# Order of the prologue loads and of the staging buffers in the fused adaLN, oscillator-scan and FFN layer kernel

A Trainium2 kernel in Tile, reviewed for correctness before it was run.

## The reference

~~~python
import numpy as np
import jax
import jax.numpy as jnp
def _softmax(x, axis=-1):
    return jax.nn.softmax(x, axis=axis)
def _gelu(x):
    return jax.nn.gelu(x, approximate=True)
def _silu(x):
    return jax.nn.silu(x)
def _sigmoid(x):
    return jax.nn.sigmoid(x)
def _layernorm(x, axis=-1, eps=1e-05):
    m = jnp.mean(x, axis=axis, keepdims=True)
    v = jnp.var(x, axis=axis, keepdims=True)
    return (x - m) / jnp.sqrt(v + eps)
def _scatter_add(tgt, idx, src, axis=0):
    return tgt.at[idx].add(src)
def _segment_sum(src, seg, n):
    return jax.ops.segment_sum(src, seg, n)
kernel_name = 'mk_adaln_d1_jaxref_r2_c5599c'
def setup_inputs(seed: int=0):
    np.random.seed(seed)
    _w = jnp.asarray
    def _L0_attn_setup():
        import jax, jax.numpy as jnp
        import numpy as np
        DT = 0.01
        OMEGA_MAX = 100.0
        key = jax.random.key(seed)
        ks = jax.random.split(key, 7)
        B, T, D, M = (4, 2048, 512, 64)
        N = 2 * M
        u = jax.random.normal(ks[0], (B, T, D), dtype=jnp.float32)
        W_omega = jax.random.normal(ks[1], (M, D), dtype=jnp.float32) * 0.02
        b_omega = jnp.ones((M,), dtype=jnp.float32)
        W_zeta = jax.random.normal(ks[2], (M, D), dtype=jnp.float32) * 0.02
        b_zeta = jnp.zeros((M,), dtype=jnp.float32)
        W_B = jax.random.normal(ks[3], (N, D), dtype=jnp.float32) * (0.1 / np.sqrt(D))
        b_B = jnp.zeros((N,), dtype=jnp.float32)
        C = jax.random.normal(ks[4], (D, N), dtype=jnp.float32) * 0.01
        D_mat = jax.random.normal(ks[5], (D, D), dtype=jnp.float32) * 0.01
        return dict(u=u, W_omega=W_omega, b_omega=b_omega, W_zeta=W_zeta, b_zeta=b_zeta, W_B=W_B, b_B=b_B, C=C, D_mat=D_mat)
    _L0_attn_in = _L0_attn_setup()
    def _L0_ffn_setup():
        import jax, jax.numpy as jnp
        import numpy as np
        DIM = 512
        def _reference_tuple_inner(x, W_r, W_k, W_v, mu_r, mu_k):
            B, T, C = x.shape
            x_prev = jnp.concatenate([jnp.zeros((B, 1, C), x.dtype), x[:, :-1, :]], axis=1)
            xr = mu_r * x + (1.0 - mu_r) * x_prev
            xk = mu_k * x + (1.0 - mu_k) * x_prev
            r = jax.nn.sigmoid(jnp.einsum('btc,dc->btd', xr, W_r))
            k = jnp.einsum('btc,dc->btd', xk, W_k)
            k_act = jnp.square(jax.nn.relu(k))
            out = r * jnp.einsum('btc,dc->btd', k_act, W_v)
            new_state = x[:, -1, :]
            return (out, new_state)
        key = jax.random.key(seed)
        ks = jax.random.split(key, 6)
        B, T, C = (8, 1024, DIM)
        x = jax.random.normal(ks[0], (B, T, C), dtype=jnp.float32)
        s = 1.0 / np.sqrt(C)
        W_r = jax.random.uniform(ks[1], (C, C), jnp.float32, -s, s)
        W_k = jax.random.uniform(ks[2], (C, C), jnp.float32, -s, s)
        W_v = jax.random.uniform(ks[3], (C, C), jnp.float32, -s, s)
        mu_r = jax.random.uniform(ks[4], (C,), jnp.float32)
        mu_k = jax.random.uniform(ks[5], (C,), jnp.float32)
        return {'x': x, 'W_r': W_r, 'W_k': W_k, 'W_v': W_v, 'mu_r': mu_r, 'mu_k': mu_k}
    _L0_ffn_in = _L0_ffn_setup()
    _L0_c = _w((lambda *s: np.random.randn(*s).astype(np.float32) * 0.05)(4, 512))
    _L0_wmod = _w((lambda *s: np.random.randn(*s).astype(np.float32) * 0.05)(512, 6 * 512) * 512 ** (-0.5))
    _d = {'L0_attn_u': _L0_attn_in['u'], 'L0_attn_W_omega': _L0_attn_in['W_omega'], 'L0_attn_b_omega': _L0_attn_in['b_omega'], 'L0_attn_W_zeta': _L0_attn_in['W_zeta'], 'L0_attn_b_zeta': _L0_attn_in['b_zeta'], 'L0_attn_W_B': _L0_attn_in['W_B'], 'L0_attn_b_B': _L0_attn_in['b_B'], 'L0_attn_C': _L0_attn_in['C'], 'L0_attn_D_mat': _L0_attn_in['D_mat'], 'L0_ffn_W_r': _L0_ffn_in['W_r'], 'L0_ffn_W_k': _L0_ffn_in['W_k'], 'L0_ffn_W_v': _L0_ffn_in['W_v'], 'L0_ffn_mu_r': _L0_ffn_in['mu_r'], 'L0_ffn_mu_k': _L0_ffn_in['mu_k'], 'L0_c': _L0_c, 'L0_wmod': _L0_wmod}
    _x0 = _d['L0_attn_u']
    _d['L0_attn_u'] = jax.random.normal(jax.random.fold_in(jax.random.key(seed), 1), (4, 2048, 512), dtype=_x0.dtype)
    del _x0
    return _d
def reference(L0_attn_u, L0_attn_W_omega, L0_attn_b_omega, L0_attn_W_zeta, L0_attn_b_zeta, L0_attn_W_B, L0_attn_b_B, L0_attn_C, L0_attn_D_mat, L0_ffn_W_r, L0_ffn_W_k, L0_ffn_W_v, L0_ffn_mu_r, L0_ffn_mu_k, L0_c, L0_wmod):
    def _L0_attn_ref(u, W_omega, b_omega, W_zeta, b_zeta, W_B, b_B, C, D_mat):
        import jax, jax.numpy as jnp
        import numpy as np
        DT = 0.01
        OMEGA_MAX = 100.0
        B, T, D = u.shape
        M = W_omega.shape[0]
        omega = jax.nn.softplus(jnp.einsum('btd,md->btm', u, W_omega) + b_omega)
        omega = jnp.clip(omega, 0.0001, OMEGA_MAX)
        zeta = jax.nn.sigmoid(jnp.einsum('btd,md->btm', u, W_zeta) + b_zeta)
        A = omega * omega
        S = 1.0 / (1.0 + DT * DT * A)
        d = 1.0 - zeta
        F = jnp.einsum('btd,nd->btn', u, W_B) + b_B
        def step(x, inp):
            A_t, S_t, d_t, F_t = inp
            z = x[:, :M]
            y = x[:, M:]
            z_new = d_t * (S_t * z - DT * A_t * S_t * y)
            y_new = d_t * (DT * S_t * z + S_t * y)
            x_new = jnp.concatenate([z_new, y_new], axis=-1) + F_t
            return (x_new, x_new)
        x0 = jnp.zeros((B, 2 * M), dtype=u.dtype)
        tm = lambda a: jnp.swapaxes(a, 0, 1)
        _, xs = jax.lax.scan(step, x0, (tm(A), tm(S), tm(d), tm(F)))
        xs = jnp.swapaxes(xs, 0, 1)
        y = jnp.einsum('btn,dn->btd', xs, C) + jnp.einsum('bte,de->btd', u, D_mat)
        return y
    def _L0_ffn_ref(x, W_r, W_k, W_v, mu_r, mu_k):
        import jax, jax.numpy as jnp
        import numpy as np
        DIM = 512
        def _reference_tuple_inner(x, W_r, W_k, W_v, mu_r, mu_k):
            B, T, C = x.shape
            x_prev = jnp.concatenate([jnp.zeros((B, 1, C), x.dtype), x[:, :-1, :]], axis=1)
            xr = mu_r * x + (1.0 - mu_r) * x_prev
            xk = mu_k * x + (1.0 - mu_k) * x_prev
            r = jax.nn.sigmoid(jnp.einsum('btc,dc->btd', xr, W_r))
            k = jnp.einsum('btc,dc->btd', xk, W_k)
            k_act = jnp.square(jax.nn.relu(k))
            out = r * jnp.einsum('btc,dc->btd', k_act, W_v)
            new_state = x[:, -1, :]
            return (out, new_state)
        return _reference_tuple_inner(x, W_r, W_k, W_v, mu_r, mu_k)[0]
    x = L0_attn_u
    mod = (_silu(L0_c) @ L0_wmod).reshape(L0_c.shape[0], 6, 1, -1)
    sa, ca, ga, sb, cb, gb = (mod[:, 0], mod[:, 1], mod[:, 2], mod[:, 3], mod[:, 4], mod[:, 5])
    ga = (2 * (ga >= 0) - 1) * jnp.maximum(jnp.abs(ga), 0.25)
    gb = (2 * (gb >= 0) - 1) * jnp.maximum(jnp.abs(gb), 0.25)
    h = _layernorm(x, axis=-1) * (1 + ca) + sa
    x = x + ga * _L0_attn_ref(h, L0_attn_W_omega, L0_attn_b_omega, L0_attn_W_zeta, L0_attn_b_zeta, L0_attn_W_B, L0_attn_b_B, L0_attn_C, L0_attn_D_mat)
    h = _layernorm(x, axis=-1) * (1 + cb) + sb
    x = x + gb * _L0_ffn_ref(h, L0_ffn_W_r, L0_ffn_W_k, L0_ffn_W_v, L0_ffn_mu_r, L0_ffn_mu_k)
    return x
_drawn_inputs = setup_inputs
def setup_inputs(seed=0):
    import zlib
    import numpy as np
    out = dict(_drawn_inputs(seed))
    spreads = {'L0_attn_b_omega': (1.0, 0.6), 'L0_attn_b_zeta': (0.0, 0.8), 'L0_attn_b_B': (0.0, 0.8)}
    factors = {'L0_attn_W_omega': 8.0,
     'L0_attn_W_zeta': 8.0,
     'L0_attn_W_B': 8.0,
     'L0_attn_C': 8.0,
     'L0_ffn_W_r': 8.0,
     'L0_ffn_W_k': 3.042,
     'L0_ffn_W_v': 2.768,
     'L0_ffn_mu_r': 8.0,
     'L0_ffn_mu_k': 5.032}
    for name, (base, spread) in spreads.items():
        noise = np.random.default_rng([zlib.crc32(name.encode()), seed]).standard_normal(out[name].shape)
        drawn = base * np.exp(spread * noise) if base else spread * noise
        out[name] = jnp.asarray(drawn.astype(out[name].dtype))
    for name, factor in factors.items():
        out[name] = (out[name] * factor).astype(out[name].dtype)
    return out
~~~

## The kernel before

This version deadlocked:

~~~text
DeadlockException: Deadlock detected!
Tile xs_0_3_151 (needed by I-152, InstDMACopy from kernel.py::89) is waiting for a slot of tag 'x' of pool 'p3' (bufs=3); all of that tag's slots are held by xs_0_0_134, xs_0_1_140, xs_0_2_146.
If the tiles on a line above must be live at the same time, raise bufs= for their tag or give some of them another tag.
  line 728, in kernel: with _tile.TileContext(nc) as tc:
~~~

~~~python
from contextlib import ExitStack
import concourse.bass as bass
import concourse.tile as tile
from concourse import mybir
from concourse.bass import ts
from concourse.masks import make_identity
from concourse._compat import with_exitstack
F32 = mybir.dt.float32
AF = mybir.ActivationFunctionType
ALU = mybir.AluOpType
PSUM = bass.MemoryType.PSUM
DRAM = bass.MemoryType.DRAM
DT = 0.01
OMEGA_MIN = 0.0001
OMEGA_MAX = 100.0
GATE_MIN = 0.25
EPS = 1e-5
P = 128
B, T, D, M = 4, 2048, 512, 64
KC = D // P
W = 256
NT = W // P
Q = B // 2
L = 8
NB = T // W
NCH = W // L
QC = Q * NCH
class Unit:
    def __init__(self, i):
        self.s, self.b = divmod(i, B)
        self.t0 = self.s * W
        self.tag = f"{self.s}_{self.b}"
@with_exitstack
def adaln_layer_kernel(ctx: ExitStack, tc: tile.TileContext, x, x_t, c_t, wmod, w_gate, w_b, b_gate, b_f, c_mat, d_mat,
                       w_r, w_k, w_v, mu_r, mu_k, out):
    nc = tc.nc
    const = ctx.enter_context(tc.tile_pool(name="const", bufs=1))
    dram = ctx.enter_context(tc.tile_pool(name="dram", bufs=1, space=DRAM))
    ident = const.tile([P, P], F32, name="ident")
    make_identity(nc, ident)
    ctx.enter_context(tc.manual_schedule())
    ones = const.tile([P, P], F32, name="ones")
    neg_half = const.tile([P, NT], F32, name="neg_half")
    start = const.tile([P, 2, Q], F32, name="start")
    mod = const.tile([P, 5, KC, B], F32, name="mod")
    gb = const.tile([P, KC, B], F32, name="gb")
    d0 = const.tile([P, B, D], F32, name="d0")
    cg = const.tile([P, B, D], F32, name="cg")
    dg = const.tile([P, B, KC, D], F32, name="dg")
    wgb = const.tile([P, B, KC, 4 * M], F32, name="wgb")
    wvb = const.tile([P, B, KC, D], F32, name="wvb")
    bias = const.tile([P, 2, B], F32, name="bias")
    rs = const.tile([P, B, T // P], F32, name="rs")
    now_f = const.tile([P, B, 2, KC], F32, name="now_f")
    prev_f = const.tile([P, B, 2, KC], F32, name="prev_f")
    first_f = const.tile([P, B, 2, KC], F32, name="first_f")
    carry = const.tile([P, B, KC], F32, name="carry")
    wr = const.tile([P, KC, D], F32, name="wr")
    wk = const.tile([P, KC, D], F32, name="wk")
    bcol = const.tile([P, 2], F32, name="bcol")
    mus = const.tile([P, 2, KC], F32, name="mus")
    omus = const.tile([P, 2, KC], F32, name="omus")
    ct = const.tile([P, KC, B], F32, name="ct")
    sig = const.tile([P, KC, B], F32, name="sig")
    st = const.tile([P, KC, B], F32, name="st")
    p1 = ctx.enter_context(tc.tile_pool(name="p1", bufs=1))
    p2 = ctx.enter_context(tc.tile_pool(name="p2", bufs=2))
    p3 = ctx.enter_context(tc.tile_pool(name="p3", bufs=3))
    ps1 = ctx.enter_context(tc.tile_pool(name="ps1", bufs=1, space=PSUM))
    ps2 = ctx.enter_context(tc.tile_pool(name="ps2", bufs=2, space=PSUM))
    ps3 = ctx.enter_context(tc.tile_pool(name="ps3", bufs=3, space=PSUM))
    def load_transposed(u):
        t = p3.tile([P, KC, W], F32, tag="xt", name=f"xt_{u.tag}")
        for n in range(NT):
            nc.sync.dma_start(t[:, :, ts(n, P)], x_t[u.b, u.t0 // P + n])
        return t
    def tile_stats(src, mv, name):
        stats = p2.tile([P, 6], F32, tag="stats", name=f"stats_{name}")
        nc.vector.bn_stats(stats, src)
        nc.vector.bn_aggr(mv, stats)
    pre_of, f_of, y_of = {}, {}, {}
    class Gates:
        def __init__(self, unit):
            self.u = unit
            self.r = rs[:, unit.b, unit.t0 // P : unit.t0 // P + NT]
        def load_pair(self):
            t = p3.tile([P, NT, D], F32, tag="x", name=f"xs_{self.u.tag}")
            u = self.u
            nc.sync.dma_start(t, x[u.b, u.t0 : u.t0 + W, :].rearrange("(n p) d -> p n d", p=P))
            self.xs = [t[:, n, :] for n in range(NT)]
        def load(self):
            self.xs = []
            for n in range(NT):
                t = p3.tile([P, D], F32, tag="xs", name=f"xs_{self.u.tag}_{n}")
                nc.sync.dma_start(t, x[self.u.b, self.u.t0 + n * P : self.u.t0 + (n + 1) * P, :])
                self.xs.append(t)
        def norm(self):
            tag = self.u.tag
            mv = p2.tile([P, NT, 2], F32, tag="mv", name=f"mv_a{tag}")
            for n in range(NT):
                tile_stats(self.xs[n], mv[:, n, :], f"a{tag}_{n}")
            var = p2.tile([P, NT], F32, tag="var", name=f"var_{tag}")
            nc.vector.tensor_scalar_add(var, mv[:, :, 1], EPS)
            nc.gpsimd.tensor_tensor(self.r, var, neg_half, ALU.pow)
        def send(self):
            self.row = dram.tile([W], F32, tag=f"st{self.u.tag}", name=f"st_{self.u.tag}")
            nc.sync.dma_start(self.row.rearrange("(n p) -> p n", p=P), self.r)
        def load_t(self):
            self.xt = load_transposed(self.u)
        def spread(self):
            self.bc = p2.tile([P, W], F32, tag="bc", name=f"bc_{self.u.tag}")
            nc.sync.dma_start(self.bc, self.row.unsqueeze(0).broadcast_to([P, W]))
        def diagonal(self):
            self.diag = p3.tile([P, D], F32, tag="xs", name=f"diag_{self.u.tag}")
            for n in range(NT):
                nc.vector.tensor_scalar_mul(self.diag[:, ts(n, P)], ident, self.r[:, n : n + 1])
        def spread_now(self):
            self.bc = p2.tile([P, W], F32, tag="bc", name=f"bc_{self.u.tag}")
            pb = ps3.tile([P, W], F32, tag="px", name=f"pb_{self.u.tag}")
            for n in range(NT):
                nc.tensor.matmul(pb[:, ts(n, P)], ones, self.diag[:, ts(n, P)], start=True, stop=True)
            nc.scalar.copy(self.bc, pb)
        def project(self):
            u = self.u
            s, b = u.s, u.b
            if s not in pre_of:
                pre_of[s] = p2.tile([P, 2, L, Q, NCH], F32, tag="pre", name=f"pre_{s}")
                f_of[s] = p2.tile([P, 2, L, Q, NCH], F32, tag="f", name=f"f_{s}")
            self.pg = ps1.tile([P, 2, W], F32, tag="pg", name=f"pg_{u.tag}")
            for i in range(2):
                for k in range(KC):
                    nc.tensor.matmul(
                        self.pg[:, i, :], wgb[:, b, k, ts(i, P)], self.xt[:, k, :], start=(k == 0), stop=(k == KC - 1)
                    )
        def hand_over(self):
            u = self.u
            s, b = u.s, u.b
            g = p1.tile([P, 2, W], F32, tag="g", name=f"g_{u.tag}")
            nc.vector.tensor_mul(g, self.pg, self.bc.unsqueeze(1).broadcast_to([P, 2, W]))
            q, hs = b // 2, slice((b % 2) * M, (b % 2) * M + M)
            for i, dst in enumerate((pre_of[s], f_of[s])):
                for j in range(2):
                    src = slice(j * M, j * M + M)
                    nc.scalar.activation(
                        dst[hs, j, :, q, :].rearrange("p l c -> p c l"),
                        g[src, i, :].rearrange("p (c l) -> p c l", l=L),
                        AF.Identity,
                        bias=bias[src, i, b : b + 1],
                    )
    def scan(s):
        env = {}
        def soften_act():
            pre = env["pre"] = pre_of[s]
            env["f"] = f_of[s]
            o, z = (pre[:, j].rearrange("p l q c -> p (l q c)") for j in range(2))
            t = env["t"] = p1.tile([P, Q * W], F32, tag="soft", name=f"soft_{s}")
            nc.scalar.activation(t, o, AF.Abs)
            nc.scalar.activation(t, t, AF.Exp, scale=-1.0)
            nc.scalar.activation(z, z, AF.Exp)
            nc.scalar.activation(t, t, AF.Ln, bias=1.0)
        def soften(lo, hi):
            pre, t = env["pre"], env["t"][:, lo:hi]
            o, z = (pre[:, j].rearrange("p l q c -> p (l q c)")[:, lo:hi] for j in range(2))
            nc.vector.scalar_tensor_tensor(o, o, 0.0, t, ALU.max, ALU.add)
            nc.vector.tensor_scalar(o, o, OMEGA_MIN, OMEGA_MAX, ALU.max, ALU.min)
            nc.vector.scalar_tensor_tensor(o, o, DT, o, ALU.mult, ALU.mult)
            nc.vector.tensor_scalar(t, o, DT, 1.0, ALU.mult, ALU.add)
            nc.vector.scalar_tensor_tensor(z, z, 1.0, t, ALU.add, ALU.mult)
            nc.vector.reciprocal(z, z)
        def at(name, kind, l):
            return env[name][:, kind, l].rearrange("p q c -> p (q c)")
        def both(l):
            return env["f"][:, :, l].rearrange("p i q c -> p i (q c)")
        cols = []
        def chunk_step(l):
            new = p2.tile([P, 2, 3, QC], F32, tag="new", name=f"new_{s}_{l}")
            gl, al = at("pre", 0, l), at("pre", 1, l)
            if l == 0:
                nc.scalar.copy(new[:, 0, 0], al)
                nc.scalar.copy(new[:, 1, 1], al)
                nc.scalar.copy(new[:, :, 2], both(0))
                nc.vector.tensor_scalar_mul(new[:, 1, 0], al, DT)
                nc.vector.scalar_tensor_tensor(new[:, 0, 1], al, -1.0, gl, ALU.mult, ALU.mult)
                cols.append(new)
                return
            prev = cols[-1]
            uv = p1.tile([P, 2, 3, QC], F32, tag="uv", name=f"uv_{s}_{l}")
            gv = p1.tile([P, 3, QC], F32, tag="gv", name=f"gv_{s}_{l}")
            nc.vector.tensor_mul(
                uv.rearrange("p i j n -> p (i j) n"),
                prev.rearrange("p i j n -> p (i j) n"),
                al.unsqueeze(1).broadcast_to([P, 6, QC]),
            )
            nc.vector.tensor_mul(gv, uv[:, 1], gl.unsqueeze(1).broadcast_to([P, 3, QC]))
            nc.vector.scalar_tensor_tensor(new[:, 1], uv[:, 0], DT, uv[:, 1], ALU.mult, ALU.add)
            nc.vector.tensor_sub(new[:, 0], uv[:, 0], gv)
            nc.vector.tensor_add(new[:, :, 2, :], new[:, :, 2, :], both(l))
            cols.append(new)
        levels = []
        def join(v):
            if v == 0:
                levels.append(cols[-1])
            low = levels[-1].rearrange("p i j (n two) -> p i j n two", two=2)
            n = QC >> (v + 1)
            early, late = low[:, :, :, :, 0], low[:, :, :, :, 1]
            up = p1.tile([P, 2, 3, n], F32, tag=f"up{v}", name=f"up_{s}_{v}")
            tmp = p1.tile([P, 2, 3, QC // 2], F32, tag="uptmp", name=f"uptmp_{s}_{v}")[:, :, :, :n]
            for i, dst in enumerate((up, tmp)):
                nc.vector.tensor_mul(
                    dst,
                    early[:, i].unsqueeze(1).broadcast_to([P, 2, 3, n]),
                    late[:, :, i, :].unsqueeze(2).broadcast_to([P, 2, 3, n]),
                )
            nc.vector.tensor_add(
                up.rearrange("p i j n -> p (i j) n"),
                up.rearrange("p i j n -> p (i j) n"),
                tmp.rearrange("p i j n -> p (i j) n"),
            )
            nc.vector.tensor_add(up[:, :, 2, :], up[:, :, 2, :], late[:, :, 2, :])
            levels.append(up)
        def apply(dst, m, state, n):
            pr = p1.tile([P, 2, 2, QC // 2], F32, tag="pr", name=f"pr_{s}_{n}_{len(levels)}")[:, :, :, :n]
            nc.vector.tensor_mul(pr, m[:, :, 0:2], state.unsqueeze(1).broadcast_to([P, 2, 2, n]))
            nc.vector.tensor_add(pr[:, :, 0, :], pr[:, :, 0, :], pr[:, :, 1, :])
            nc.vector.tensor_add(dst, pr[:, :, 0, :], m[:, :, 2])
        def fall_start():
            sts = env["sts"] = p1.tile([P, 2, QC], F32, tag="sts", name=f"sts_{s}")
            sc = sts.rearrange("p i (q c) -> p i q c", q=Q)
            nc.vector.tensor_copy(sc[:, :, :, 0], start)
            apply(start, levels.pop(), sc[:, :, :, 0], Q)
        def fall():
            m = levels.pop().rearrange("p i j (n two) -> p i j n two", two=2)[:, :, :, :, 0]
            n = QC >> (len(levels) + 1)
            step = QC // n
            by = env["sts"].rearrange("p i (n r) -> p i n r", r=step)
            apply(by[:, :, :, step // 2], m, by[:, :, :, 0], n)
        def state_step(l):
            prev = env["sts"] if l == 0 else both(l - 1)
            now = both(l)
            uv = p1.tile([P, 2, QC], F32, tag="uv2", name=f"uv2_{s}_{l}")
            uf = p1.tile([P, 2, QC], F32, tag="uf2", name=f"uf2_{s}_{l}")
            gv = p1.tile([P, QC], F32, tag="gv2", name=f"gv2_{s}_{l}")
            nc.vector.tensor_mul(uv, prev, at("pre", 1, l).unsqueeze(1).broadcast_to([P, 2, QC]))
            nc.vector.tensor_mul(gv, uv[:, 1], at("pre", 0, l))
            nc.vector.tensor_add(uf, uv, now)
            nc.vector.tensor_sub(now[:, 0], uf[:, 0], gv)
            nc.vector.scalar_tensor_tensor(now[:, 1], uv[:, 0], DT, uf[:, 1], ALU.mult, ALU.add)
        def by_batch():
            y_of[s] = p2.tile([P, B, W], F32, tag="y", name=f"y_{s}")
            for q in range(Q):
                for i in range(2):
                    t = env["pre"][:, i].rearrange("p l q c -> p (l q c)")[:, ts(q, W)]
                    nc.scalar.copy(t.rearrange("p (c l) -> p l c", l=L), env["f"][:, i, :, q, :])
                    for r in range(2):
                        nc.sync.dma_start(y_of[s][ts(i, M), 2 * q + r, :], t[ts(r, M), :])
        depth = NCH.bit_length() - 1
        return (
            [(soften_act, 0), None]
            + [(lambda h=h: soften(h * W, (h + 1) * W), 3.5) for h in range(2)]
            + [(lambda l=l: chunk_step(l), 1.5 if l else 0.7) for l in range(L)]
            + [(lambda v=v: join(v), 1.0) for v in range(depth)]
            + [(fall_start, 0.8)]
            + [(fall, 0.6) for v in range(depth)]
            + [(lambda l=l: state_step(l), 1.25) for l in range(L)]
            + [None, (by_batch, 0)]
        )
    class Finish:
        def __init__(self, unit):
            self.u, self.tag = unit, f"c{unit.tag}"
        def load(self):
            u = self.u
            self.x = p3.tile([P, NT, D], F32, tag="x", name=f"x_{u.tag}")
            nc.sync.dma_start(self.x, x[u.b, u.t0 : u.t0 + W, :].rearrange("(n p) d -> p n d", p=P))
            self.h = load_transposed(u)
        def shift(self):
            xt = self.x
            nc.gpsimd.tensor_tensor(xt, xt, d0[:, self.u.b, :].unsqueeze(1).broadcast_to([P, NT, D]), ALU.add)
        def direct(self, n):
            u = self.u
            pd = ps3.tile([P, D], F32, tag="px", name=f"pd_{self.tag}_{n}")
            for k in range(KC):
                nc.tensor.matmul(pd, self.h[:, k, ts(n, P)], dg[:, u.b, k, :], start=(k == 0), stop=(k == KC - 1))
            return pd
        def add_direct(self, n, pd):
            u, xt = self.u, self.x[:, n, :]
            r = rs[:, u.b, u.t0 // P + n : u.t0 // P + n + 1]
            nc.vector.scalar_tensor_tensor(xt, pd, r, xt, ALU.mult, ALU.add)
        def early(self):
            for n in range(NT):
                self.add_direct(n, self.direct(n))
            self.has_direct = True
        has_direct = False
        def attend(self, between):
            xt, u = self.x, self.u
            mv = p2.tile([P, NT, 2], F32, tag="mv", name=f"mv_{self.tag}")
            for n in range(NT):
                pd = None if self.has_direct else self.direct(n)
                pc = ps3.tile([P, D], F32, tag="px", name=f"pc_{self.tag}_{n}")
                nc.tensor.matmul(pc, y_of[u.s][:, u.b, ts(n, P)], cg[:, u.b, :], start=True, stop=True)
                if pd is not None:
                    self.add_direct(n, pd)
                nc.vector.tensor_add(xt[:, n, :], xt[:, n, :], pc)
                tile_stats(xt[:, n, :], mv[:, n, :], f"{self.tag}_{n}")
                if n == 0:
                    between()
            rstd = p2.tile([P, NT], F32, tag="rstd", name=f"rstd_{self.tag}")
            nmr = p2.tile([P, NT], F32, tag="nmr", name=f"nmr_{self.tag}")
            nc.vector.tensor_scalar_add(rstd, mv[:, :, 1], EPS)
            nc.vector.tensor_scalar_mul(nmr, mv[:, :, 0], -1.0)
            nc.gpsimd.tensor_tensor(rstd, rstd, neg_half, ALU.pow)
            nc.gpsimd.tensor_tensor(nmr, nmr, rstd, ALU.mult)
            self.xn = p1.tile([P, NT, D], F32, tag="xn", name=f"xn_{self.tag}")
            for n in range(NT):
                nc.scalar.activation(
                    self.xn[:, n, :], xt[:, n, :], AF.Identity, bias=nmr[:, n : n + 1], scale=rstd[:, n : n + 1]
                )
        def mix(self, between):
            xn, b = self.xn, self.u.b
            mixed = self.mixed = p1.tile([P, 2, KC, W], F32, tag="mixed", name=f"mixed_{self.tag}")
            edge = p2.tile([P, 2, KC], F32, tag="edge", name=f"edge_{self.tag}")
            if self.u.s == 0:
                nc.gpsimd.tensor_copy(edge, first_f[:, b])
            else:
                nc.gpsimd.tensor_tensor(
                    edge, prev_f[:, b], carry[:, b, :].unsqueeze(1).broadcast_to([P, 2, KC]), ALU.mult
                )
            pts = []
            for g in range(KC // 2):
                pt = ps2.tile([P, 2, W], F32, tag="pt", name=f"pt_{self.tag}_{g}")
                for j in range(2):
                    for n in range(NT):
                        nc.tensor.transpose(pt[:, j, ts(n, P)], xn[:, n, ts(2 * g + j, P)], ident)
                pts.append(pt)
            for i in (1, 0):
                for k in (0, 2, 1, 3):
                    pt, m = pts[k // 2][:, k % 2, :], mixed[:, i, k, :]
                    nc.scalar.activation(
                        m, pt, AF.Identity, bias=mod[:, 2, k, b : b + 1], scale=now_f[:, b, i, k : k + 1]
                    )
                    nc.vector.scalar_tensor_tensor(
                        m[:, 1:], pt[:, : W - 1], prev_f[:, b, i, k : k + 1], m[:, 1:], ALU.mult, ALU.add
                    )
                nc.gpsimd.tensor_tensor(mixed[:, i, :, 0], mixed[:, i, :, 0], edge[:, i, :], ALU.add)
                if i == 1:
                    between()
            for g, pt in enumerate(pts):
                nc.vector.tensor_copy(carry[:, b, 2 * g : 2 * g + 2], pt[:, :, W - 1])
        def key(self):
            mixed = self.mixed
            act = self.act = p1.tile([P, KC, W], F32, tag="act", name=f"act_{self.tag}")
            for e in range(KC // 2):
                pk = ps2.tile([P, 2, W], F32, tag="pm", name=f"pk_{self.tag}_{e}")
                for j in range(2):
                    for k in range(KC):
                        nc.tensor.matmul(
                            pk[:, j, :], wk[:, k, ts(2 * e + j, P)], mixed[:, 1, k, :],
                            start=(k == 0), stop=(k == KC - 1),
                        )
                a = act[:, 2 * e : 2 * e + 2, :]
                nc.scalar.activation(a, pk, AF.Relu)
                nc.scalar.activation(a, a, AF.Square)
        def receptance(self):
            mixed = self.mixed
            self.r = []
            for n in range(NT):
                pr = ps2.tile([P, D], F32, tag="pm", name=f"pr_{self.tag}_{n}")
                for k in range(KC):
                    nc.tensor.matmul(pr, mixed[:, 0, k, ts(n, P)], wr[:, k, :], start=(k == 0), stop=(k == KC - 1))
                r = p2.tile([P, D], F32, tag="r", name=f"r_{self.tag}_{n}")
                nc.scalar.activation(r, pr, AF.Sigmoid)
                self.r.append(r)
        def value(self, between):
            act, xt, u = self.act, self.x, self.u
            for n in range(NT):
                pv = ps2.tile([P, D], F32, tag="pm", name=f"pv_{self.tag}_{n}")
                for k in range(KC):
                    nc.tensor.matmul(pv, act[:, k, ts(n, P)], wvb[:, u.b, k, :], start=(k == 0), stop=(k == KC - 1))
                r = self.r[n]
                nc.vector.tensor_mul(r, pv, r)
                nc.vector.tensor_add(r, r, xt[:, n, :])
                nc.sync.dma_start(out[u.b, u.t0 + n * P : u.t0 + (n + 1) * P, :], r)
                if n == 0:
                    between()
    fin = [Finish(Unit(i)) for i in range(NB * B)]
    gts = [Gates(Unit(i)) for i in range(NB * B)]
    def wmod_to(dst, j, pieces=1):
        for h in range(pieces):
            n = KC // pieces
            nc.sync.dma_start(
                dst[:, h * n : (h + 1) * n, :],
                wmod[h * n * P : (h + 1) * n * P, ts(j, D)].rearrange("(k p) n -> p k n", p=P),
            )
        return dst
    nc.sync.dma_start(ct, c_t.rearrange("(k p) b -> p k b", p=P))
    wm_ca = wmod_to(wvb[:, 0], 1, pieces=4)
    wraw = p1.tile([P, KC, 2, 2 * M], F32, tag="xn", name="wraw")
    for i, src in enumerate((w_gate, w_b)):
        nc.scalar.dma_start(wraw[:, :, i, :], src.rearrange("(k p) n -> p k n", p=P))
    nc.scalar.dma_start(bcol[:, 0], b_gate.rearrange("j m -> (j m)"))
    nc.scalar.dma_start(bcol[:, 1], b_f.rearrange("j m -> (j m)"))
    dm = [
        p2.tile([P, KC // 2, D], F32, tag="y", name="dm0"),
        p1.tile([P, KC // 2, D], F32, tag="act", name="dm1"),
    ]
    room = p2.tile([P, 2, D], F32, tag="y", name="room")
    craw, mag = room[:, 0, :], room[:, 1, :]
    nc.vector.memset(ones, 1.0)
    nc.vector.memset(neg_half, -0.5)
    nc.vector.memset(start, 0.0)
    nc.scalar.activation(sig, ct, AF.Sigmoid)
    nc.vector.tensor_mul(st, ct, sig)
    for h in range(2):
        nc.scalar.dma_start(dm[h], d_mat[h * D // 2 : (h + 1) * D // 2, :].rearrange("(k p) n -> p k n", p=P))
    nc.scalar.dma_start(craw, c_mat)
    for i, mu in enumerate((mu_r, mu_k)):
        nc.scalar.dma_start(mus[:, i, :], mu.rearrange("(k p) -> p k", p=P))
    wn = p1.tile([P, KC, D], F32, tag="mixed", name="wn")
    nc.scalar.dma_start(wn, w_v.rearrange("(k p) n -> p k n", p=P))
    gts[0].load_pair()
    wm_sa = wmod_to(wvb[:, 2], 0)
    gts[0].load_t()
    gts[1].load_pair()
    wm_ga = wmod_to(wvb[:, 1], 2)
    gts[1].load_t()
    gts[2].load_pair()
    gts[2].load_t()
    gts[3].load_pair()
    wm_cb = wmod_to(wvb[:, 0], 4)
    def mod_rows(wm, j):
        pr = ps2.tile([P, D], F32, tag="pm", name=f"pmod{j}")
        for k in range(KC):
            nc.tensor.matmul(pr[:B, :], st[:, k, :], wm[:, k, :], start=(k == 0), stop=(k == KC - 1))
        return pr
    def mod_row(pr, j, plus):
        row = p2.tile([P, D], F32, tag="r", name=f"mrow{j}")
        nc.scalar.activation(row[:B, :], pr[:B, :], AF.Identity, bias=float(plus))
        return row
    def mod_cols(row, j, dst):
        pt = ps2.tile([P, KC, B], F32, tag="pt", name=f"pmt{j}")
        for k in range(KC):
            nc.tensor.transpose(pt[:, k, :], row[:B, ts(k, P)], ident[:B, :B])
        nc.vector.tensor_copy(dst, pt)
    def broadcast_rows(dst, rows, name):
        there = dram.tile([B, D], F32, tag=name, name=name)
        nc.gpsimd.dma_start(there, rows)
        nc.gpsimd.dma_start(dst, there.unsqueeze(0).broadcast_to([P, B, D]))
    def shared_weights(b):
        pw = ps3.tile([P, 4 * M], F32, tag="px", name=f"pw{b}")
        for k in range(KC):
            nc.tensor.matmul(
                pw, mod[:, 4, k, b : b + 1].broadcast_to([P, P]), wraw[:, k].rearrange("p i n -> p (i n)"),
                start=(k == 0), stop=(k == KC - 1),
            )
        for k in range(KC):
            nc.vector.scalar_tensor_tensor(
                wgb[:, b, k, :], wraw[:, k].rearrange("p i n -> p (i n)"), mod[:, 1, k, b : b + 1], pw,
                ALU.mult, ALU.subtract,
            )
    ga = wvb[:, 3]
    def d_gate(b, h):
        nc.gpsimd.tensor_tensor(
            dg[:, b, 2 * h : 2 * h + 2, :], dm[h], ga[:, b, :].unsqueeze(1).broadcast_to([P, KC // 2, D]), ALU.mult
        )
    def c_gate(b):
        nc.gpsimd.tensor_tensor(cg[:, b, :], craw, ga[:, b, :], ALU.mult)
    def d_centre(b):
        pm = ps3.tile([P, D], F32, tag="px", name=f"pdm{b}")
        for k in range(KC):
            nc.tensor.matmul(
                pm, mod[:, 4, k, b : b + 1].broadcast_to([P, P]), dg[:, b, k, :], start=(k == 0), stop=(k == KC - 1)
            )
        for k in range(KC):
            nc.vector.scalar_tensor_tensor(
                dg[:, b, k, :], dg[:, b, k, :], mod[:, 1, k, b : b + 1], pm, ALU.mult, ALU.subtract
            )
    def d_rows():
        pr = ps2.tile([P, D], F32, tag="pm", name="pd0")
        for k in range(KC):
            nc.tensor.matmul(pr[:B, :], mod[:, 0, k, :], dm[k // 2][:, k % 2, :], start=(k == 0), stop=(k == KC - 1))
        row = p2.tile([P, D], F32, tag="r", name="d0row")
        nc.vector.tensor_mul(row[:B, :], pr[:B, :], mag[:B, :])
        broadcast_rows(d0, row[:B, :], "rowsd")
    def shift_factors():
        nc.vector.tensor_scalar(omus, mus, -1.0, 1.0, ALU.mult, ALU.add)
        for b in range(B):
            scale = mod[:, 3, :, b].unsqueeze(1).broadcast_to([P, 2, KC])
            shift = mod[:, 2, :, b].unsqueeze(1).broadcast_to([P, 2, KC])
            nc.gpsimd.tensor_tensor(now_f[:, b], mus, scale, ALU.mult)
            nc.gpsimd.tensor_tensor(prev_f[:, b], omus, scale, ALU.mult)
            nc.gpsimd.tensor_tensor(first_f[:, b], omus, shift, ALU.mult)
        nc.vector.tensor_scalar_mul(first_f, first_f, -1.0)
    def value_weights(jobs):
        parts = []
        def scaled(b, k):
            t = p2.tile([P, D], F32, tag="r", name=f"wvs_{b}_{k}")
            nc.scalar.mul(t, wn[:, k, :], gb[:, k, b : b + 1])
            return t
        def turned(b, k, t):
            pt = ps2.tile([P, KC, P], F32, tag="pt", name=f"pwv_{b}_{k}")
            for e in range(KC):
                nc.tensor.transpose(pt[:, e, :], t[:, ts(e, P)], ident)
            return pt
        for j, (b, k) in enumerate(jobs):
            if j == 0:
                parts.append(scaled(b, k))
            pt = turned(b, k, parts[j])
            if j + 1 < len(jobs):
                parts.append(scaled(*jobs[j + 1]))
            nc.scalar.copy(wvb[:, b, :, ts(k, P)], pt)
    side = []
    def take(budget):
        if side and side[0] is None:
            side.pop(0)
        while side and side[0] is not None and budget > 0:
            f, cost = side.pop(0)
            f()
            budget -= cost
    pr = mod_rows(wm_ca, 1)
    row = mod_row(pr, 1, 1.0)
    mod_cols(row, 1, mod[:, 1])
    nc.vector.tensor_scalar_mul(mod[:, 4], mod[:, 1], 1.0 / D)
    gts[0].norm()
    shared_weights(0)
    shared_weights(1)
    gts[0].diagonal()
    shared_weights(2)
    pr = mod_rows(wm_sa, 0)
    row = mod_row(pr, 0, 0.0)
    gts[0].spread_now()
    mod_cols(row, 0, mod[:, 0])
    gts[1].norm()
    pb = ps2.tile([P, 2, B], F32, tag="pt", name="pbias")
    for i in range(2):
        for k in range(KC):
            nc.tensor.matmul(pb[:, i, :], wraw[:, k, i, :], mod[:, 0, k, :], start=(k == 0), stop=(k == KC - 1))
    nc.vector.tensor_add(bias, pb, bcol.unsqueeze(2).broadcast_to([P, 2, B]))
    gts[0].project()
    gts[1].diagonal()
    gts[2].norm()
    gts[0].hand_over()
    pr = mod_rows(wm_ga, 2)
    gts[2].diagonal()
    sgn = p2.tile([P, D], F32, tag="r", name="sgn2")
    nc.vector.tensor_scalar(sgn[:B, :], pr[:B, :], 0.0, 2.0, ALU.is_ge, ALU.mult)
    nc.scalar.activation(mag[:B, :], pr[:B, :], AF.Abs)
    nc.vector.tensor_scalar_max(mag[:B, :], mag[:B, :], GATE_MIN)
    nc.vector.scalar_tensor_tensor(mag[:B, :], sgn[:B, :], 1.0, mag[:B, :], ALU.subtract, ALU.mult)
    gts[3].norm()
    broadcast_rows(ga, mag[:B, :], "rows2")
    gts[3].load_t()
    wm_sb = wmod_to(wvb[:, 1], 3)
    wm_gb = wmod_to(wvb[:, 2], 5)
    gts[4].load()
    gts[4].load_t()
    gts[1].spread_now()
    gts[1].project()
    gts[3].diagonal()
    gts[1].hand_over()
    shared_weights(3)
    gts[2].spread_now()
    gts[2].project()
    gts[2].hand_over()
    for b in range(2):
        d_gate(b, 0)
        d_gate(b, 1)
        c_gate(b)
    gts[3].spread_now()
    gts[3].project()
    gts[4].norm()
    gts[4].send()
    gts[5].load()
    gts[5].load_t()
    fin[0].load()
    gts[3].hand_over()
    d_rows()
    side += scan(0)
    take(0.1)
    for dst, src in ((wk, w_k), (wr, w_r)):
        nc.scalar.dma_start(dst, src.rearrange("(k p) n -> p k n", p=P))
    d_centre(0)
    gts[5].norm()
    gts[5].send()
    gts[4].spread()
    take(7)
    pr = mod_rows(wm_cb, 4)
    row4 = mod_row(pr, 4, 1.0)
    pr = mod_rows(wm_sb, 3)
    row3 = mod_row(pr, 3, 0.0)
    d_centre(1)
    mod_cols(row4, 4, mod[:, 3])
    mod_cols(row3, 3, mod[:, 2])
    take(3.5)
    pr = mod_rows(wm_gb, 5)
    row5 = mod_row(pr, 5, 0.0)
    mod_cols(row5, 5, gb)
    gsgn = const.tile([P, KC, B], F32, name="gsgn")
    nc.vector.tensor_scalar(gsgn, gb, 0.0, 2.0, ALU.is_ge, ALU.mult)
    nc.scalar.activation(gb, gb, AF.Abs)
    nc.vector.tensor_scalar_max(gb, gb, GATE_MIN)
    nc.vector.scalar_tensor_tensor(gb, gsgn, 1.0, gb, ALU.subtract, ALU.mult)
    shift_factors()
    gts[4].project()
    take(3)
    gts[4].hand_over()
    fin[1].load()
    gts[5].spread()
    fin[0].shift()
    fin[1].shift()
    jobs = [(b, k) for b in range(B) for k in range(KC)]
    value_weights(jobs[:4])
    fin[0].early()
    take(4.5)
    gts[5].project()
    take(2)
    gts[5].hand_over()
    value_weights(jobs[4:8])
    gts[6].load()
    gts[6].load_t()
    take(5)
    gts[6].norm()
    gts[6].send()
    fin[1].early()
    value_weights(jobs[8:12])
    take(100)
    take(1)
    value_weights(jobs[12:])
    gts[6].spread()
    gts[7].load()
    gts[6].project()
    fin[0].attend(lambda: None)
    d_gate(2, 0)
    gts[6].hand_over()
    gts[7].norm()
    gts[7].send()
    gts[7].load_t()
    fin[0].mix(lambda: d_gate(2, 1))
    c_gate(2)
    d_gate(3, 0)
    d_gate(3, 1)
    c_gate(3)
    gts[7].spread()
    gts[8].load()
    gts[8].load_t()
    gts[9].load()
    for i, f in enumerate(fin):
        at = i % B
        ahead = fin[i + 1] if i + 1 < len(fin) else None
        g = gts[i + 8] if i + 8 < len(gts) else None
        g1 = gts[i + 9] if i + 9 < len(gts) else None
        if at == B - 1:
            take(100)
        if i + 2 < len(fin):
            fin[i + 2].load()
        if i + 10 < len(gts):
            gts[i + 10].load()
        f.key()
        if i == 0:
            d_centre(2)
            gts[7].project()
            gts[7].hand_over()
            side += scan(1)
            take(0.1)
            gts[8].norm()
            gts[8].send()
        if i == 1:
            d_centre(3)
        if g1:
            g1.norm()
            g1.send()
        if at == B - 2:
            left = sum(e[1] for e in side if e)
            a, a2, b_, c = 0.45 * left, 0.11 * left, 0.33 * left, 0.11 * left
        else:
            a, a2, b_, c = 5.5, 1.2, 4.0, 1.2
        take(a)
        if ahead:
            ahead.attend(lambda: take(a2))
        take(b_)
        f.receptance()
        if ahead:
            ahead.mix(fin[i + 2].shift if i + 2 < len(fin) else lambda: None)
        if i == 0:
            gts[8].spread()
        if g1:
            g1.load_t()
            g1.spread()
        if g:
            g.project()
            g.hand_over()
        f.value(lambda: take(c))
        if at == B - 1 and i + 8 < len(gts):
            assert not side
            side += scan(i // B + 2)
            take(0.1)
_OUT = ((B, T, D), "float32")
def kernel(**inputs):
    import numpy as _np
    import concourse.bacc as _bacc
    import concourse.tile as _tile
    from concourse import mybir as _mybir
    from concourse.bass_utils import run_bass_kernel_spmd as _run
    g = {k: _np.asarray(v) for k, v in inputs.items()}
    laid = {
        "x": g["L0_attn_u"],
        "x_t": g["L0_attn_u"].reshape(B, T // P, P, KC, P).transpose(0, 1, 4, 3, 2),
        "c_t": g["L0_c"].T,
        "wmod": g["L0_wmod"],
        "w_gate": _np.concatenate([g["L0_attn_W_omega"], g["L0_attn_W_zeta"]], axis=0).T,
        "w_b": g["L0_attn_W_B"].T,
        "b_gate": _np.stack([g["L0_attn_b_omega"], g["L0_attn_b_zeta"]]),
        "b_f": g["L0_attn_b_B"].reshape(2, M),
        "c_mat": g["L0_attn_C"].T,
        "d_mat": g["L0_attn_D_mat"].T,
        "w_r": g["L0_ffn_W_r"].T,
        "w_k": g["L0_ffn_W_k"].T,
        "w_v": g["L0_ffn_W_v"],
        "mu_r": g["L0_ffn_mu_r"],
        "mu_k": g["L0_ffn_mu_k"],
    }
    nc = _bacc.Bacc("TRN2", target_bir_lowering=False, num_devices=1)
    arrays, args = {}, []
    for name, a in laid.items():
        a = _np.ascontiguousarray(a)
        arrays[f"in_{name}_dram"] = a
        args.append(nc.dram_tensor(f"in_{name}_dram", a.shape, _mybir.dt.from_np(a.dtype), kind="ExternalInput").ap())
    dt = _mybir.dt.from_np(_np.dtype(_OUT[1]))
    args.append(nc.dram_tensor("out_0_dram", _OUT[0], dt, kind="ExternalOutput").ap())
    with _tile.TileContext(nc) as tc:
        adaln_layer_kernel(tc, *args)
    r = _run(nc, [arrays], core_ids=[0])
    return r.results[0]["out_0_dram"]
~~~

## The change

The kernel runs a whole adaLN layer in 256-token units: layer norm, a chunked oscillator scan, a gated output projection and a token-mixing FFN, all in a hand-written order. To fit SBUF, the modulation weights are staged inside `wvb`, and the raw `d_mat` and `c_mat` borrow slots of the later `y` and `act` tiles. The change moves the fourth unit's `x` load and the second weight load into `wvb[:, 0]` behind `gts[0].norm()`. The first `x` slot is then free and `wm_ca` has been read before either is asked for.

~~~diff
--- before.py
+++ after.py
@@ -423,10 +423,8 @@
     wm_ga = wmod_to(wvb[:, 1], 2)
     gts[1].load_t()
     gts[2].load_pair()
     gts[2].load_t()
-    gts[3].load_pair()
-    wm_cb = wmod_to(wvb[:, 0], 4)
     def mod_rows(wm, j):
         pr = ps2.tile([P, D], F32, tag="pm", name=f"pmod{j}")
         for k in range(KC):
             nc.tensor.matmul(pr[:B, :], st[:, k, :], wm[:, k, :], start=(k == 0), stop=(k == KC - 1))
@@ -519,8 +517,10 @@
     row = mod_row(pr, 1, 1.0)
     mod_cols(row, 1, mod[:, 1])
     nc.vector.tensor_scalar_mul(mod[:, 4], mod[:, 1], 1.0 / D)
     gts[0].norm()
+    wm_cb = wmod_to(wvb[:, 0], 4)
+    gts[3].load_pair()
     shared_weights(0)
     shared_weights(1)
     gts[0].diagonal()
     shared_weights(2)
~~~

## The check

The check is the build for the chip, then a run in the instruction-level simulator with its race detector on. The run must end, and the outputs must be finite and agree with the reference within bounds. The ways it can end:

A. it passes
B. a data race: two accesses to the same memory (SBUF, PSUM or DRAM) that nothing orders, a PSUM bank conflict among them
C. a semaphore race: a wait that different increments can meet, or an increment or clear that is not ordered with a wait and can change what the wait sees
D. deadlock or hang: instructions wait on each other for ever, whether the build finds the cycle, the simulator stops, or the run times out
E. NaN or inf turns up in an output or on the way
F. wrong values: finite, but they differ from the reference by more than the check allows
G. a read of memory that was never written or still holds another tile's data, or an access out of bounds
H. the build refuses the kernel: no space, an operand or instruction that the hardware rules do not allow, or a check of the builder such as low-precision accumulation
I. the chip stops the program with an error

## The review, before the run

**The moved lines.** Tag `x` of `p3` has three slots, held by `xs_0_0`, `xs_0_1` and `xs_0_2`. The only readers of `xs_0_0` are the `bn_stats` calls in `gts[0].norm()`. `gts[3].load_pair()` now follows them, so the reported wait is gone.

`wm_cb = wmod_to(wvb[:, 0], 4)` used to precede `mod_rows(wm_ca, 1)`, which reads the same bytes. It now follows that read, so row 1 comes from the right columns. `wm_sb` and `wm_gb` also follow the reads of `wm_ga` and `wm_sa`.

**What the order means.** `tc.manual_schedule()` keeps at least each engine's code order. With free reordering, the earlier version could have run `bn_stats` on `xs_0_0` and released its slot. A slot wait is therefore fatal when the release lies behind the waiter on some engine's queue.

**Tag `y` of `p2`, two slots.** The prologue writes `dm0` and `room` (`craw`, `mag`), which fills both. `by_batch` creates `y_0` under the same tag and first writes it with `nc.sync.dma_start(y_of[s][ts(i, M), ...])`.

- The budgets 7, 3.5, 3, 4.5, 2 and 5 take scan 0 through two softens, eight chunk steps, five joins, `fall_start` and two falls.
- `take(100)` runs to the last `None`, and `take(1)` runs `by_batch`.
- At that point `dm0` is still needed by `d_gate(2, 0)` and `d_gate(3, 0)`. `room` is still needed by `c_gate(2)` and `c_gate(3)`.
- All four are gpsimd instructions placed after `fin[0].attend(lambda: None)`.
- `attend` issues `nc.gpsimd.tensor_tensor(rstd, rstd, neg_half, ALU.pow)`. Its input comes from `bn_stats` of `xt` plus `pc`, and `pc` is a matmul over `y_of[0]`.

So `y_0` waits for a slot, the slot waits for `d_gate` or `c_gate`, gpsimd reaches those only after the `pow`, and the `pow` waits for `y_0`. The cycle closes with per-engine order alone.

**Earlier waits of the same kind.** At `gts[4].load()`, tag `xs` (three slots) holds `diag_0_1`, `diag_0_2` and `xs_1_0_0`. `xs_1_0_1` needs `gts[1].spread_now()`, which is later in the code. At `gts[4].load_t()`, tag `xt` holds units 1, 2 and 3, and the release is `gts[1].project()`, also later. PE can reach both without anything behind them on sync, so per-engine order survives. A strict global order would already stop here.

**A fault behind the first.** `ga = wvb[:, 3]`, and `value_weights(jobs[12:])` overwrites all of `wvb[:, 3]` before `d_gate(2, ...)`, `d_gate(3, ...)` and both late `c_gate` calls read it. Batches 2 and 3 would be gated by FFN weights of a few hundredths instead of a gate of at least 0.25. That is a value error, but it can only show in a kernel that builds.

**Checked and found safe.**
- `act`: the last use of `dm1` is `d_gate(3, 1)`, before `fin[0].key()`.
- `mixed`: `wn` is finished before `fin[0].mix`.
- `xn`: `wraw` is finished at `shared_weights(3)`.
- `r`: at most two tiles are live, both in `value_weights` and for `row4`/`row3`.
- `new`: two live in `chunk_step`; the last one is released by the final `fall`.
- Main loop: `x` peaks at three units, and `xt` at three (for example gates 8, gates 9 and `fin[2].h`).
- PSUM: `pg` 1, `pm` 2, `pt` 2 and `px` 3 make exactly eight banks.
- SBUF: at most about 207 KiB per partition, inside the roughly 208 KiB that the Trainium skill's SBUF page gives as usable.
- Shapes and operands: the earlier version traced the whole kernel and stopped only at the exit of `TileContext`, so builder checks made while tracing are met.
- Semaphores: none are written by hand.

**Least trusted place.** The sharing of tag `y` between `dm0`, `room` and `y_0`: three live tiles in two slots.

Chances: A 2%, B 0.5%, C 0.5%, D 92%, E 0.5%, F 3%, G 0.5%, H 0.9%, I 0.1%.

Forecast: D

## The result

The version deadlocked.

~~~text
DeadlockException: Deadlock detected!
Tile y_0_897 (needed by I-899, InstDMACopy from kernel.py::255) is waiting for a slot of tag 'y' of pool 'p2' (bufs=2); all of that tag's slots are held by dm0_119, room_121.
If the tiles on a line above must be live at the same time, raise bufs= for their tag or give some of them another tag.
  line 728, in kernel: with _tile.TileContext(nc) as tc:
~~~

## The repair

A later version passed the same check. Against the failing version:

~~~diff
--- before.py
+++ after.py
@@ -111,7 +111,7 @@
             self.bc = p2.tile([P, W], F32, tag="bc", name=f"bc_{self.u.tag}")
             nc.sync.dma_start(self.bc, self.row.unsqueeze(0).broadcast_to([P, W]))
         def diagonal(self):
-            self.diag = p3.tile([P, D], F32, tag="xs", name=f"diag_{self.u.tag}")
+            self.diag = cg[:, self.u.b, :W]
             for n in range(NT):
                 nc.vector.tensor_scalar_mul(self.diag[:, ts(n, P)], ident, self.r[:, n : n + 1])
         def spread_now(self):
@@ -398,19 +398,15 @@
         nc.scalar.dma_start(wraw[:, :, i, :], src.rearrange("(k p) n -> p k n", p=P))
     nc.scalar.dma_start(bcol[:, 0], b_gate.rearrange("j m -> (j m)"))
     nc.scalar.dma_start(bcol[:, 1], b_f.rearrange("j m -> (j m)"))
-    dm = [
-        p2.tile([P, KC // 2, D], F32, tag="y", name="dm0"),
-        p1.tile([P, KC // 2, D], F32, tag="act", name="dm1"),
-    ]
-    room = p2.tile([P, 2, D], F32, tag="y", name="room")
-    craw, mag = room[:, 0, :], room[:, 1, :]
+    dm = wr
+    room = p2.tile([P, B, W], F32, tag="y", name="room").rearrange("p b w -> p (b w)")
+    craw, mag = room[:, :D], room[:, D:]
     nc.vector.memset(ones, 1.0)
     nc.vector.memset(neg_half, -0.5)
     nc.vector.memset(start, 0.0)
     nc.scalar.activation(sig, ct, AF.Sigmoid)
     nc.vector.tensor_mul(st, ct, sig)
-    for h in range(2):
-        nc.scalar.dma_start(dm[h], d_mat[h * D // 2 : (h + 1) * D // 2, :].rearrange("(k p) n -> p k n", p=P))
+    nc.scalar.dma_start(dm, d_mat.rearrange("(k p) n -> p k n", p=P))
     nc.scalar.dma_start(craw, c_mat)
     for i, mu in enumerate((mu_r, mu_k)):
         nc.scalar.dma_start(mus[:, i, :], mu.rearrange("(k p) -> p k", p=P))
@@ -457,7 +453,7 @@
     ga = wvb[:, 3]
     def d_gate(b, h):
         nc.gpsimd.tensor_tensor(
-            dg[:, b, 2 * h : 2 * h + 2, :], dm[h], ga[:, b, :].unsqueeze(1).broadcast_to([P, KC // 2, D]), ALU.mult
+            dg[:, b, 2 * h : 2 * h + 2, :], dm[:, 2 * h : 2 * h + 2, :], ga[:, b, :].unsqueeze(1).broadcast_to([P, KC // 2, D]), ALU.mult
         )
     def c_gate(b):
         nc.gpsimd.tensor_tensor(cg[:, b, :], craw, ga[:, b, :], ALU.mult)
@@ -474,7 +470,7 @@
     def d_rows():
         pr = ps2.tile([P, D], F32, tag="pm", name="pd0")
         for k in range(KC):
-            nc.tensor.matmul(pr[:B, :], mod[:, 0, k, :], dm[k // 2][:, k % 2, :], start=(k == 0), stop=(k == KC - 1))
+            nc.tensor.matmul(pr[:B, :], mod[:, 0, k, :], dm[:, k, :], start=(k == 0), stop=(k == KC - 1))
         row = p2.tile([P, D], F32, tag="r", name="d0row")
         nc.vector.tensor_mul(row[:B, :], pr[:B, :], mag[:B, :])
         broadcast_rows(d0, row[:B, :], "rowsd")
@@ -490,8 +486,12 @@
     def value_weights(jobs):
         parts = []
         def scaled(b, k):
-            t = p2.tile([P, D], F32, tag="r", name=f"wvs_{b}_{k}")
-            nc.scalar.mul(t, wn[:, k, :], gb[:, k, b : b + 1])
+            if b == B - 1:
+                t = src = p3.tile([P, D], F32, tag="xs", name=f"wvs_{b}_{k}")
+                nc.sync.dma_start(src, w_v[ts(k, P), :])
+            else:
+                t, src = p2.tile([P, D], F32, tag="r", name=f"wvs_{b}_{k}"), wn[:, k, :]
+            nc.scalar.mul(t, src, gb[:, k, b : b + 1])
             return t
         def turned(b, k, t):
             pt = ps2.tile([P, KC, P], F32, tag="pt", name=f"pwv_{b}_{k}")
@@ -575,8 +575,7 @@
     d_rows()
     side += scan(0)
     take(0.1)
-    for dst, src in ((wk, w_k), (wr, w_r)):
-        nc.scalar.dma_start(dst, src.rearrange("(k p) n -> p k n", p=P))
+    nc.scalar.dma_start(wk, w_k.rearrange("(k p) n -> p k n", p=P))
     d_centre(0)
     gts[5].norm()
     gts[5].send()
@@ -623,7 +622,6 @@
     value_weights(jobs[8:12])
     take(100)
     take(1)
-    value_weights(jobs[12:])
     gts[6].spread()
     gts[7].load()
     gts[6].project()
@@ -637,6 +635,7 @@
     c_gate(2)
     d_gate(3, 0)
     d_gate(3, 1)
+    nc.gpsimd.dma_start(wr, w_r.rearrange("(k p) n -> p k n", p=P))
     c_gate(3)
     gts[7].spread()
     gts[8].load()
@@ -651,7 +650,7 @@
             take(100)
         if i + 2 < len(fin):
             fin[i + 2].load()
-        if i + 10 < len(gts):
+        if i + 10 < len(gts) and i != 1:
             gts[i + 10].load()
         f.key()
         if i == 0:
@@ -667,6 +666,9 @@
         if g1:
             g1.norm()
             g1.send()
+        if i == 1:
+            value_weights(jobs[3 * KC :])
+            gts[i + 10].load()
         if at == B - 2:
             left = sum(e[1] for e in side if e)
             a, a2, b_, c = 0.45 * left, 0.11 * left, 0.33 * left, 0.11 * left
~~~

## Which parts matter

Each of these was run through the same check:

- the repair without its part at lines 114 to 114 (from `self.diag = p3.tile([P, D], F32, tag="xs", name=f"diag_{self.u.tag}")`) of the failing version: passed the check
- only the part of the repair at lines 401 to 413 (from `dm = [`) of the failing version: was refused by the build ("AssertionError: tensor_tensor partition size mismatch: AP[0] has 128 partitions, AP[1] has 4 partitions /   line 725, in kernel: adaln_layer_kernel(tc, *args) /   line 560, in adaln_layer_kernel: d_gate(b, 0)")
- the repair without its part at lines 460 to 477 (from `dg[:, b, 2 * h : 2 * h + 2, :], dm[h], ga[:, b, :].unsqueeze(1).broadc`) of the failing version: was refused by the build ("AssertionError: tensor_tensor partition size mismatch: AP[0] has 128 partitions, AP[1] has 4 partitions /   line 731, in kernel: adaln_layer_kernel(tc, *args) /   line 564, in adaln_layer_kernel: d_gate(b, 0)")
- the repair without its part at lines 493 to 579 (from `t = p2.tile([P, D], F32, tag="r", name=f"wvs_{b}_{k}")`) of the failing version: deadlocked ("DeadlockException: Deadlock detected! / Tile mixed_c0_0_962 (needed by I-975, InstActivation from kernel.py::337) is waiting for a slot of tag 'mixed' of pool 'p1' (bufs=1); all of that tag's slots are held by wn_129. / Tile xs_2_1_1_1012 (needed by I-1013, InstDMACopy from kernel.py::95) is waiting for a slot of tag 'xs' of pool 'p3' (bufs=3); all of that tag's slots are held by xs_2_0_0_1003, xs_2_0_1_1005, xs_2_1_0_1010.")
- the repair without its part at lines 626 to 640 (from `value_weights(jobs[12:])`) of the failing version: gave wrong values ("output 0 (4, 2048, 512): relative error 8.083e-01 (under 2e-2 is asked for); farthest at (2, 321, 238): 88.82449340820312 for -0.21085219085216522")
- the repair without its part at lines 654 to 670 (from `if i + 10 < len(gts):`) of the failing version: gave wrong values ("output 0 (4, 2048, 512): relative error 3.422e+01 (under 2e-2 is asked for); farthest at (3, 1616, 41): 3612.514892578125 for -69.24684143066406")

## Why

**The fault.** Pool `p2` has `bufs=2`, so tag `y` has two slots, and three tiles with that tag must be live at once. Two of them are prologue tiles: `dm0` (half of `d_mat`) and `room` (`craw` and `mag`). The third is `y_0`.

Code order:

1. `dm0` and `room` are filled in the prologue and take both slots.
2. `take(100)` runs scan 0 to its last `None`. `take(1)` then runs `by_batch`, whose `nc.sync.dma_start(y_of[s][ts(i, M), 2 * q + r, :], t[ts(r, M), :])` is the first write of `y_0`. This is the waiter.
3. `fin[0].attend(lambda: None)` follows. Its `pc` matmul reads `y_of[0]`, and `pc` feeds `xt`, the statistics and `nc.gpsimd.tensor_tensor(rstd, rstd, neg_half, ALU.pow)`.
4. Only then come the holders' last readers, all on gpsimd: `d_gate(2, 0)` and `d_gate(3, 0)` for `dm0`, `c_gate(2)` and `c_gate(3)` for `room`.

So `y_0` waits for step 4. Step 4 stands behind the `pow` on gpsimd, and the `pow` waits for `y_0`. The tool names exactly these tiles: `y_0_897`, held by `dm0_119, room_121`. The gpsimd leg is read from the code; the message does not print it.

The moved lines did not create this. They removed the `xs_0_3` wait that the build had reported first. The lines at fault stand unchanged in both versions.

**What cures it.** `dm = wr` takes `d_mat` out of tag `y`, so `room` and `y_0` fit the two slots. `room` is free after `c_gate(3)`, long before `y_1`. This is a cure: `wr` is idle until `w_r` is needed, and its load now follows `d_gate(3, 1)`. That part alone was refused by the build, because the old `dm[h]` now indexes partitions. The edits in `d_gate` and `d_rows` are its necessary companions.

**A second fault, masked by the deadlock.** `ga = wvb[:, 3]` is still read by `d_gate` and `c_gate` for batches 2 and 3 after `value_weights(jobs[12:])` overwrites it. The repair moves that call to `i == 1`.

- Without the `i == 1` part, batch-3 value weights are never written. The run gave relative error 3.422e+01, farthest in batch 3.
- Without the part at 626 to 640, the run gave 8.083e-01. That run both kept the early overwrite and never loaded `w_r`, so it does not separate the two causes.
- Without the part at 493 to 579, `mixed_c0_0` waits for `wn`, because the late call still reads `wn`. Hence the reload of `w_v` for batch 3. That part also drops the early `w_r` load into `wr`, whose effect the deadlock hides.

**No bearing.** The `diagonal` change: the repair passed without it.

**Not settled.** The reshaping of `room` keeps 1024 elements per partition, so it should not change the slot count; not run separately. The move of `gts[i + 10].load()` at `i == 1` was not run apart from the late `value_weights` call.

## On a chip

The build stops with the deadlock, so nothing of this version reaches a chip. If the same order and waits were emitted by hand, gpsimd would stand at the `pow` for ever and the program would hang. That rests on the code and on the Trainium skill's page "PSUM — Partial Sum Buffer", which calls the GpSimd queue strict FIFO; it was not run.

## The review in hindsight

The forecast was D, and the tag named as least trusted is the one the tool named. The deciding step was to ask whether the repaired wait was the only one of its kind. The review went through tags `x`, `y`, `xs`, `xt`, `act`, `mixed`, `xn` and `r`, which prologue and loop tiles share; the list was not complete (`bc` and `mv`, for example, are missing). It ran the `take` budgets to learn where `by_batch` lands, and then looked for the last readers of `dm0` and `room`. It closed the cycle with "gpsimd reaches those only after the `pow`, and the `pow` waits for `y_0`", which needs per-engine order only.

It also judged the earlier `xs` and `xt` waits at `gts[4]` survivable. For `xs`, the run of the repair without its `diagonal` part passed with those tiles back in the tag, so that judgement holds.

The value fault it named behind the deadlock, the early overwrite of `ga`, fits the repair's move of `value_weights(jobs[12:])`. The wrong-value run that kept the early call also lacked the `w_r` load, so it does not prove that fault alone.

The SBUF total of "about 207 KiB" was stated without its sum, and no run shown confirms it.

## What to carry to other kernels

When a deadlock message is fixed by moving one load, treat the message as the first wait found and count the other shared tags again. For each tag that lends prologue slots to loop tiles, put the first write of the new tile and the last reads of the old ones in code order. Then ask whether an engine must pass an instruction that depends on the new tile before it reaches those reads. Do the same for raw data parked in a tile that later receives its final contents, as with `ga` in `wvb[:, 3]`: there nothing deadlocks.
